# FFN second layer recast with stationary expert weights, bias applied on ScalarE, and the result transposed back on TensorE

A Trainium2 kernel in raw Bass, reviewed for correctness before it was run.

## The reference

~~~python
import numpy as np
import jax
import jax.numpy as jnp
def _softmax(x, axis=-1):
    return jax.nn.softmax(x, axis=axis)
def _gelu(x):
    return jax.nn.gelu(x, approximate=True)
def _silu(x):
    return jax.nn.silu(x)
def _sigmoid(x):
    return jax.nn.sigmoid(x)
def _layernorm(x, axis=-1, eps=1e-05):
    m = jnp.mean(x, axis=axis, keepdims=True)
    v = jnp.var(x, axis=axis, keepdims=True)
    return (x - m) / jnp.sqrt(v + eps)
def _scatter_add(tgt, idx, src, axis=0):
    return tgt.at[idx].add(src)
def _segment_sum(src, seg, n):
    return jax.ops.segment_sum(src, seg, n)
kernel_name = 'mk_metaformer_d1_conv_nhwc256_r2_c9ecb4'
def setup_inputs(seed: int=0):
    np.random.seed(seed)
    _w = jnp.asarray
    def _rec_inputs():
        import jax
        import jax.numpy as jnp
        _gk = jax.random.key(seed)
        x = -0.0003929 + 0.9999 * jax.random.normal(jax.random.fold_in(_gk, 1), (16, 32, 32, 128), jnp.float32)
        return x
    x = _rec_inputs()
    def _L0_conv_setup():
        import jax, jax.numpy as jnp
        import numpy as np
        from jax import lax
        EXPAND = 32
        CHANNELS = 128
        def _conv(A, W, padding):
            return lax.conv_general_dilated(A, W, (1, 1), padding, dimension_numbers=('NHWC', 'HWIO', 'NHWC'))
        key = jax.random.key(seed)
        ks = jax.random.split(key, 7)
        x = jax.random.normal(ks[0], (16, 32, 32, 128), dtype=jnp.float32)
        s = 0.05
        w1 = jax.random.normal(ks[1], (1, 1, CHANNELS, EXPAND), dtype=jnp.float32) * s
        b1 = jax.random.normal(ks[2], (1, 1, 1, EXPAND), dtype=jnp.float32) * s
        w2 = jax.random.normal(ks[3], (3, 3, CHANNELS, EXPAND), dtype=jnp.float32) * s
        b2 = jax.random.normal(ks[4], (1, 1, 1, EXPAND), dtype=jnp.float32) * s
        w3 = jax.random.normal(ks[5], (1, 1, CHANNELS, 1), dtype=jnp.float32) * s
        b3 = jax.random.normal(ks[6], (1, 1, 1, 1), dtype=jnp.float32) * s
        return {'x': x, 'w1': w1, 'b1': b1, 'w2': w2, 'b2': b2, 'w3': w3, 'b3': b3}
    _L0_conv_all = _L0_conv_setup()
    _L0_conv_in = {k: v for k, v in _L0_conv_all.items() if k in ('w1', 'b1', 'w2', 'b2', 'w3', 'b3')}
    del _L0_conv_all
    def _L0_ffn_setup():
        import jax, jax.numpy as jnp
        import numpy as np
        B, N, D = (16, 2048, 128)
        NUM_EXPERTS, TOP_K, HEADS = (4, 2, 4)
        N_EDGES = 524288
        LN_EPS = 1e-05
        def _layernorm(x, g, b):
            mu = x.mean(-1, keepdims=True)
            var = ((x - mu) ** 2).mean(-1, keepdims=True)
            return (x - mu) * jax.lax.rsqrt(var + LN_EPS) * g + b
        def _forward(x, edge_index, W_gat, att_src, att_dst, b_gat, ln_gamma, ln_beta, W1, b1, W2, b2):
            Bc, Nc, Dc = x.shape
            M = Bc * Nc
            x_flat = x.reshape(M, Dc)
            h = (x_flat @ W_gat).reshape(M, HEADS, NUM_EXPERTS)
            loops = jnp.arange(M, dtype=edge_index.dtype)
            src = jnp.concatenate([edge_index[0], loops])
            dst = jnp.concatenate([edge_index[1], loops])
            a_src = (h * att_src).sum(-1)
            a_dst = (h * att_dst).sum(-1)
            e = jax.nn.leaky_relu(a_src[src] + a_dst[dst], negative_slope=0.2)
            e_max = jax.ops.segment_max(e, dst, num_segments=M)
            ee = jnp.exp(e - e_max[dst])
            denom = jax.ops.segment_sum(ee, dst, num_segments=M)
            alpha = ee / (denom[dst] + 1e-16)
            msg = h[src] * alpha[:, :, None]
            agg = jax.ops.segment_sum(msg, dst, num_segments=M).reshape(M, HEADS * NUM_EXPERTS) + b_gat
            scores = _layernorm(agg, ln_gamma, ln_beta).reshape(M, HEADS, NUM_EXPERTS).mean(1)
            scores = scores.reshape(Bc, Nc, NUM_EXPERTS)
            topk_s, topk_i = jax.lax.top_k(scores, TOP_K)
            w = jax.nn.softmax(topk_s, axis=-1)
            out = jnp.zeros_like(x)
            for ei in range(NUM_EXPERTS):
                g = jnp.where(topk_i == ei, w, 0.0).sum(-1)
                hh = jax.nn.gelu(x @ W1[ei] + b1[ei], approximate=False)
                out = out + g[..., None] * (hh @ W2[ei] + b2[ei])
            return out
        key = jax.random.key(seed)
        ks = jax.random.split(key, 8)
        s = 0.05
        return {'x': jax.random.normal(ks[0], (B, N, D), jnp.float32), 'W_gat': jax.random.normal(ks[1], (D, HEADS * NUM_EXPERTS), jnp.float32) * s, 'att_src': jax.random.normal(ks[2], (HEADS, NUM_EXPERTS), jnp.float32) * s, 'att_dst': jax.random.normal(ks[3], (HEADS, NUM_EXPERTS), jnp.float32) * s, 'b_gat': jnp.zeros((HEADS * NUM_EXPERTS,), jnp.float32), 'ln_gamma': jnp.ones((HEADS * NUM_EXPERTS,), jnp.float32), 'ln_beta': jnp.zeros((HEADS * NUM_EXPERTS,), jnp.float32), 'W1': jax.random.normal(ks[4], (NUM_EXPERTS, D, 2 * D), jnp.float32) * s, 'b1': jnp.zeros((NUM_EXPERTS, 2 * D), jnp.float32), 'W2': jax.random.normal(ks[5], (NUM_EXPERTS, 2 * D, D), jnp.float32) * s, 'b2': jnp.zeros((NUM_EXPERTS, D), jnp.float32), 'edge_index': jax.random.randint(ks[6], (2, N_EDGES), 0, B * N, jnp.int32)}
    _L0_ffn_all = _L0_ffn_setup()
    _L0_ffn_in = {k: v for k, v in _L0_ffn_all.items() if k in ('W_gat', 'att_src', 'att_dst', 'b_gat', 'ln_gamma', 'ln_beta', 'W1', 'b1', 'W2', 'b2', 'edge_index')}
    del _L0_ffn_all
    return {'x': x, 'L0_conv_w1': _L0_conv_in['w1'], 'L0_conv_b1': _L0_conv_in['b1'], 'L0_conv_w2': _L0_conv_in['w2'], 'L0_conv_b2': _L0_conv_in['b2'], 'L0_conv_w3': _L0_conv_in['w3'], 'L0_conv_b3': _L0_conv_in['b3'], 'L0_ffn_W_gat': _L0_ffn_in['W_gat'], 'L0_ffn_att_src': _L0_ffn_in['att_src'], 'L0_ffn_att_dst': _L0_ffn_in['att_dst'], 'L0_ffn_b_gat': _L0_ffn_in['b_gat'], 'L0_ffn_ln_gamma': _L0_ffn_in['ln_gamma'], 'L0_ffn_ln_beta': _L0_ffn_in['ln_beta'], 'L0_ffn_W1': _L0_ffn_in['W1'], 'L0_ffn_b1': _L0_ffn_in['b1'], 'L0_ffn_W2': _L0_ffn_in['W2'], 'L0_ffn_b2': _L0_ffn_in['b2'], 'L0_ffn_edge_index': _L0_ffn_in['edge_index']}
def reference(x, L0_conv_w1, L0_conv_b1, L0_conv_w2, L0_conv_b2, L0_conv_w3, L0_conv_b3, L0_ffn_W_gat, L0_ffn_att_src, L0_ffn_att_dst, L0_ffn_b_gat, L0_ffn_ln_gamma, L0_ffn_ln_beta, L0_ffn_W1, L0_ffn_b1, L0_ffn_W2, L0_ffn_b2, L0_ffn_edge_index):
    import jax
    import jax.numpy as jnp
    def _L0_conv_ref(x, w1, b1, w2, b2, w3, b3):
        import jax, jax.numpy as jnp
        import numpy as np
        from jax import lax
        EXPAND = 32
        CHANNELS = 128
        def _conv(A, W, padding):
            return lax.conv_general_dilated(A, W, (1, 1), padding, dimension_numbers=('NHWC', 'HWIO', 'NHWC'))
        depth_batch = CHANNELS // EXPAND
        def step1(A, i):
            Z = _conv(A, w1, 'VALID') + b1
            A = lax.dynamic_update_slice(A, Z, (0, 0, 0, i * EXPAND))
            return (A, None)
        def step2(A, i):
            Z = _conv(A, w2, 'SAME') + b2
            A = lax.dynamic_update_slice(A, Z, (0, 0, 0, i * EXPAND))
            return (A, None)
        def step3(A, i):
            Z = _conv(A, w3, 'VALID') + b3
            A = lax.dynamic_update_slice(A, Z, (0, 0, 0, i))
            return (A, None)
        A = x
        A, _ = lax.scan(step1, A, jnp.arange(depth_batch))
        A = jax.nn.relu(A)
        A, _ = lax.scan(step2, A, jnp.arange(depth_batch))
        A = jax.nn.relu(A)
        A, _ = lax.scan(step3, A, jnp.arange(CHANNELS))
        return A + x
    def _L0_ffn_ref(x, W_gat, att_src, att_dst, b_gat, ln_gamma, ln_beta, W1, b1, W2, b2, edge_index):
        import jax, jax.numpy as jnp
        import numpy as np
        B, N, D = (16, 2048, 128)
        NUM_EXPERTS, TOP_K, HEADS = (4, 2, 4)
        N_EDGES = 524288
        LN_EPS = 1e-05
        def _layernorm(x, g, b):
            mu = x.mean(-1, keepdims=True)
            var = ((x - mu) ** 2).mean(-1, keepdims=True)
            return (x - mu) * jax.lax.rsqrt(var + LN_EPS) * g + b
        def _forward(x, edge_index, W_gat, att_src, att_dst, b_gat, ln_gamma, ln_beta, W1, b1, W2, b2):
            Bc, Nc, Dc = x.shape
            M = Bc * Nc
            x_flat = x.reshape(M, Dc)
            h = (x_flat @ W_gat).reshape(M, HEADS, NUM_EXPERTS)
            loops = jnp.arange(M, dtype=edge_index.dtype)
            src = jnp.concatenate([edge_index[0], loops])
            dst = jnp.concatenate([edge_index[1], loops])
            a_src = (h * att_src).sum(-1)
            a_dst = (h * att_dst).sum(-1)
            e = jax.nn.leaky_relu(a_src[src] + a_dst[dst], negative_slope=0.2)
            e_max = jax.ops.segment_max(e, dst, num_segments=M)
            ee = jnp.exp(e - e_max[dst])
            denom = jax.ops.segment_sum(ee, dst, num_segments=M)
            alpha = ee / (denom[dst] + 1e-16)
            msg = h[src] * alpha[:, :, None]
            agg = jax.ops.segment_sum(msg, dst, num_segments=M).reshape(M, HEADS * NUM_EXPERTS) + b_gat
            scores = _layernorm(agg, ln_gamma, ln_beta).reshape(M, HEADS, NUM_EXPERTS).mean(1)
            scores = scores.reshape(Bc, Nc, NUM_EXPERTS)
            topk_s, topk_i = jax.lax.top_k(scores, TOP_K)
            w = jax.nn.softmax(topk_s, axis=-1)
            out = jnp.zeros_like(x)
            for ei in range(NUM_EXPERTS):
                g = jnp.where(topk_i == ei, w, 0.0).sum(-1)
                hh = jax.nn.gelu(x @ W1[ei] + b1[ei], approximate=False)
                out = out + g[..., None] * (hh @ W2[ei] + b2[ei])
            return out
        return _forward(x, edge_index, W_gat, att_src, att_dst, b_gat, ln_gamma, ln_beta, W1, b1, W2, b2)
    def _gn(v, G=32, eps=1e-05):
        B_, H_, W_, C_ = v.shape
        g = v.reshape(B_, H_, W_, G, C_ // G)
        m = jnp.mean(g, axis=(1, 2, 4), keepdims=True)
        s = jnp.var(g, axis=(1, 2, 4), keepdims=True)
        return ((g - m) / jnp.sqrt(s + eps)).reshape(v.shape)
    def _ln_c(v, eps=1e-06):
        m = jnp.mean(v, axis=-1, keepdims=True)
        s = jnp.var(v, axis=-1, keepdims=True)
        return (v - m) / jnp.sqrt(s + eps)
    def _ln_t(v, eps=1e-05):
        m = jnp.mean(v, axis=-1, keepdims=True)
        s = jnp.var(v, axis=-1, keepdims=True)
        return (v - m) / jnp.sqrt(s + eps)
    def _to_tokens(v):
        B_, H_, W_, C_ = v.shape
        return v.reshape(B_, H_ * W_, C_)
    def _from_tokens(t, like):
        return t.reshape(like.shape)
    x = x + _L0_conv_ref(_ln_c(x), L0_conv_w1, L0_conv_b1, L0_conv_w2, L0_conv_b2, L0_conv_w3, L0_conv_b3)
    t = _to_tokens(x)
    t = t + _L0_ffn_ref(_ln_t(t), L0_ffn_W_gat, L0_ffn_att_src, L0_ffn_att_dst, L0_ffn_b_gat, L0_ffn_ln_gamma, L0_ffn_ln_beta, L0_ffn_W1, L0_ffn_b1, L0_ffn_W2, L0_ffn_b2, L0_ffn_edge_index)
    x = _from_tokens(t, x)
    return x
_drawn_inputs = setup_inputs
def setup_inputs(seed=0):
    import zlib
    import numpy as np
    out = dict(_drawn_inputs(seed))
    spreads = {'L0_ffn_b_gat': (0.0, 0.1),
     'L0_ffn_ln_gamma': (1.0, 0.2),
     'L0_ffn_ln_beta': (0.0, 0.309),
     'L0_ffn_b1': (0.0, 0.471),
     'L0_ffn_b2': (0.0, 0.1)}
    factors = {'L0_conv_b2': 4.194, 'L0_ffn_att_src': 5.257, 'L0_ffn_att_dst': 7.69}
    for name, (base, spread) in spreads.items():
        noise = np.random.default_rng([zlib.crc32(name.encode()), seed]).standard_normal(out[name].shape)
        drawn = base * np.exp(spread * noise) if base else spread * noise
        out[name] = jnp.asarray(drawn.astype(out[name].dtype))
    for name, factor in factors.items():
        out[name] = (out[name] * factor).astype(out[name].dtype)
    return out
~~~

## The kernel before

This version passed the check below.

Parts that the change does not touch are left out, as marked.

~~~python
from contextlib import ExitStack
from itertools import chain, islice
import concourse.bass as bass
from concourse import mybir
F32, I32, U32, BF16 = mybir.dt.float32, mybir.dt.int32, mybir.dt.uint32, mybir.dt.bfloat16
ALU, ACT, AX = mybir.AluOpType, mybir.ActivationFunctionType, mybir.AxisListType
P = 128
N_IMG, IMG_H, IMG_W, C = 16, 32, 32, 128
M = N_IMG * IMG_H * IMG_W
E = 524288
HEADS, EXPERTS = 4, 4
HE = HEADS * EXPERTS
HID = 2 * C
GROUPS, IMGS = 4, 4
TILES = IMGS * IMG_H * IMG_W // P
CHUNK = 512
CHUNKS = TILES * P // CHUNK
TPC = CHUNK // P
PADH, PADW = IMG_H + 2, IMG_W + 2
QUAD = 32
TAPS = [(dy, dx) for dy in range(3) for dx in range(3)]
FFN_CHUNKS = M // CHUNK
ROW = E // P
LISTS = 2
HALF = ROW // 2
LROW = 9 * P
LIST = P * LROW
REST = ROW - LISTS * LROW
REST_KEYS = P * REST
TAIL = HALF - LROW
PICK = LROW - TAIL
SRC_BITS = 14
KEY_BIAS = 512
REAL_END, VALID_END = M, 2 * M
BLOCKS = LROW // P
LEVELS = 7
BANK_T = 3
EVACS = BLOCKS // BANK_T
STRIDE = 64
PIVOTS = LROW // STRIDE
SHARE = 8
SPAN = 3
WINDOW = SPAN * STRIDE
GROUPS_OF_NODES = 2 * P // SHARE
WIN_COLS = 8
WIN_BUFS, PAIR_J = 3, 2
PIV_BATCH = 3
PIV_BATCHES = PIVOTS // PIV_BATCH
WIN_BATCHES = GROUPS_OF_NODES // WIN_COLS
RUN = 64
WIDTH = HEADS + HE
COLS = BLOCKS
PER_TRIP = COLS * P
TRIPS = P
FIRST_TRIPS = 5
MID_TRIPS = 42
EARLY_TRIPS = 54
MIDDLE = EARLY_TRIPS + 1
SPREAD_TRIPS = 60
ALL_TRIPS = MIDDLE + SPREAD_TRIPS
SPARE = TRIPS + 1
PAY_ROWS = (SPARE + ALL_TRIPS) * PER_TRIP
SLOTS = 24
NODES = 4
NODE_GROUPS = P // NODES
RING = 4
WIDE = RING * NODES
SUPERS = [list(range(n, n + RING)) for n in range(0, NODE_GROUPS - RING, RING)] + [[28, 29], [30], [31]]
TERMS = SLOTS + 1
PASSES = NODE_GROUPS
NEG = -1e30
STEP3_FILL = ((0, 0, 0, 0, 0, 0, 0, 0), (2, 4, 2, 0, 0, 0, 0, 0), (2, 4, 2, 0, 0, 0, 0, 0), (2, 2, 2, 2, 0, 0, 0, 0))
NORM_FILL = ((0, 2, 0, 2, 0, 2, 2, 0), (0, 0, 0, 3, 3, 3, 3, 4), (0, 0, 0, 3, 3, 3, 3, 4), (0, 0, 0, 0, 0, 2, 3, 3))
NORM_ORDER = tuple((kind, g, c) for kind, g in ((1, 0), (1, 1), (1, 2), (2, 0), (1, 3), (2, 1), (2, 2), (2, 3))
                   for c in range(CHUNKS))
STEPS_AFTER = ((0, 2, 1, 1, 1, 2, 1, 0), (0, 4, 1, 1, 1, 4, 1, 0), (0, 4, 0, 4, 0, 4, 0, 0), (0, 1, 1, 1, 1, 1, 1, 0))
AHEAD, COUNTING = 14, 2
FIRST_CHUNKS = AHEAD + COUNTING
ROUND_MAGIC = 12582912.0
def trips_before(n):
    return MIDDLE + (SPREAD_TRIPS * (n + 1) >> 5)
def issued_before(n):
    ahead = lambda i: min(ALL_TRIPS, trips_before(i) + 1) if i >= 0 else MIDDLE
    return ahead(n) - ahead(n - 1)
def key_bits_as_float(j):
    import numpy as np
    return float(np.array((j + KEY_BIAS) << SRC_BITS, np.int32).view(np.float32))
def program(nc, x, w1, b1, w2, b2, w3, b3, w_gat, att_src, att_dst, b_gat, ln_gamma, ln_beta,
            ffn_w1, ffn_b1, ffn_w2, ffn_b2, edge_index, out):
    ctx = ExitStack()
    with ctx:
        def sb(name, shape, dt=F32):
            return ctx.enter_context(nc.sbuf_tensor(name, shape, dt))
        def ps(name, shape, dt=F32):
            return ctx.enter_context(nc.psum_tensor(name, shape, dt))
        def sem(name):
            return ctx.enter_context(nc.semaphore(name))
        def bc(ap, axis, shape):
            return ap.unsqueeze(axis).to_broadcast(shape)
        x1_dram = nc.dram_tensor("x1_dram", [M, C], F32).ap()
        node_dram = nc.dram_tensor("node_dram", [M, WIDTH], F32).ap()
        adst_dram = nc.dram_tensor("adst_dram", [M, HEADS], F32).ap()
        keys_dram = nc.dram_tensor("keys_dram0", [LIST + WINDOW], F32).ap()
        rest_dram = nc.dram_tensor("rest_dram", [REST_KEYS + LIST + WINDOW], F32).ap()
        list_dram = [keys_dram, rest_dram[REST_KEYS:REST_KEYS + LIST + WINDOW]]
        ye_dram = nc.dram_tensor("ye_dram", [FFN_CHUNKS, P, TPC * CHUNK], F32).ap()
        payload = nc.dram_tensor("payload", [PAY_ROWS, WIDTH], F32).ap()
        KA, KB, KC = sb("KA", [P, ROW]), sb("KB", [P, ROW]), sb("KC", [P, ROW])
        XT = sb("XT", [P, M + IMGS * PADH * PADW - TILES * C])
        XG = sb("XG", [P, TILES * C])
        ARENA_A = sb("ARENA_A", [P, IMGS * PADH * PADW])
        ARENA_D = sb("ARENA_D", [P, IMGS * PADH * PADW])
        ARENA_Y = sb("ARENA_Y", [P, 4 * CHUNK])
# ... lines 114 to 125 left out
        Y = [ARENA_Y[:, i * CHUNK:(i + 1) * CHUNK].rearrange("p (t c) -> p t c", c=C) for i in range(2)]
        YT = [ARENA_Y[:, (2 + i) * CHUNK:(3 + i) * CHUNK] for i in range(2)]
        HH = ARENA_A[:, 0:8 * CHUNK].rearrange("p (m n) -> p m n", n=CHUNK)
        YE = [ARENA_D[:, h * 2048:(h + 1) * 2048].rearrange("p (t n) -> p t n", n=CHUNK) for h in range(2)]
# ... lines 130 to 158 left out
        hot_lo = [k[:, PIV_BATCH * 2 * P:].rearrange("p (t n) -> p t n", n=P) for k in hots]
        win_at = KC[:, 872:872 + GROUPS_OF_NODES]
        found = KC[:, 904:904 + WIN_COLS * SHARE].rearrange("p (c j) -> p c j", j=SHARE)
        end_keys = KB[0:1, LROW:LROW + WINDOW]
        down_iota = sb("down_iota", [P, P])
        ident, ones = sb("ident", [P, P]), sb("ones", [P, P])
        before = sb("before", [P, P])
        signs, part_i = sb("signs", [P, 9]), sb("part_i", [P, 1], I32)
        sign_bits = sb("sign_bits", [P, 8], I32)
        cw1, cw1_blocks = sb("cw1", [P, QUAD]), sb("cw1_blocks", [QUAD, 4, QUAD])
        comp, comp_d = (KC[0:QUAD, i * 1024:i * 1024 + 4 * (P + 4)].rearrange("p (i n) -> p i n", i=4) for i in range(2))
        w3_row, rec_a, rec_b = (KC[:, 2048 + i * P:2048 + (i + 1) * P] for i in range(3))
        E1, e1_bias = sb("E1", [P, P]), sb("e1_bias", [P, 1])
        cw2, cb2 = sb("cw2", [P, 9, QUAD]), sb("cb2", [P, 1])
        w3_col, b3_in = sb("w3_col", [P, 1]), sb("b3_in", [3, P])
        T3, b3_row = sb("T3", [P, P]), sb("b3_row", [3, P])
        node_w = sb("node_w", [P, 2 * HEADS + HE])
        att, att_w = sb("att", [P, 2, HE]), sb("att_w", [P, 2, HE])
        W1, b1c = sb("W1", [P, EXPERTS, HID]), sb("b1c", [P, 8])
        W2, b2r = sb("W2", [P, 8, C]), sb("b2r", [3, EXPERTS * C])
        b3_parts, b2_parts, ones_parts = (sb(n, [3, w], BF16) for n, w in (("b3_parts", P), ("b2_parts", EXPERTS * C), ("ones_parts", P)))
        bn = sb("bn", [P, TILES, 6])
        mean_var1, mean_var2 = (sb(f"mean_var{k}", [P, TILES, 2]) for k in (1, 2))
        std1, std2 = (sb(f"std{k}", [P, TILES]) for k in (1, 2))
        scale1, scale1x, shift1 = ([sb(f"{n}{h}", [P, TILES]) for h in range(2)] for n in ("scale1", "scale1x", "shift1"))
        scale2, shift2 = sb("scale2", [P, TILES]), sb("shift2", [P, TILES])
        node_out = sb("node_out", [P, TILES, 2 * HEADS + HE])
        key_counts, key_totals = sb("key_counts", [P, 2 * LISTS]), sb("key_totals", [P, 2 * LISTS])
        counts_f, counts_i = sb("counts_f", [1, 8]), sb("counts_i", [1, 8], I32)
        iota_i, iota_f = sb("iota_i", [P, 2 * P], I32), sb("iota_f", [P, 2 * P])
        piv_i, piv_f = sb("piv_i", [P, 3, PIVOTS], I32), sb("piv_f", [P, 2, PIVOTS])
        hist = sb("hist", [P, 2, P])
        counted = hist[:, :, :].rearrange("p g l -> p (g l)")
        cum = KC[:, 616:616 + 2 * P].rearrange("p (g l) -> p g l", l=P)
        hist_tot, hist_off = sb("hist_tot", [P, 2]), sb("hist_off", [P, 2])
        win_i, thresholds = sb("win_i", [P, 2 * P], I32), sb("thresholds", [P, 2 * P])
        last_degree, max_deg = sb("last_degree", [P, P]), sb("max_deg", [P, 1])
        src_buf = sb("src_buf", [P, COLS], I32)
        row_buf = [KC[:, at:at + COLS * WIDTH].rearrange("p (t f) -> p t f", f=WIDTH) for at in (0, 180)]
        late_buf = KC[:, 2400:2400 + COLS * WIDTH].rearrange("p (t f) -> p t f", f=WIDTH)
        last_row = sb("last_row", [P, WIDTH])
# ... lines 200 to 216 left out
        TA = [ps(f"TA{i}", [P, CHUNK]) for i in range(2)]
        MB = [ps(f"MB{i}", [P, CHUNK]) for i in range(2)]
        Z = ps("Z", [P, 2, CHUNK])
        hidden_out = ps("hidden_out", [P, 2, CHUNK])
        PF = [hidden_out[:, i, :] for i in range(2)]
        H = MB[0][:, 0:2 * P].rearrange("p (g l) -> p g l", l=P)
        PO = TA[1]
        limits_p = MB[1][:, 0:2 * P]
        a_dst, run_max = (k[:, :].rearrange("p (l g) -> p l g", g=HEADS) for k in MB)
        exp_out = TA[0][:, 0:NODES * TERMS * HEADS]
        exps = exp_out.rearrange("p (c k g) -> p c k g", c=NODES, g=HEADS)
        unused = TA[1][:, 0:NODES * SLOTS].rearrange("p (c k) -> p c k", k=SLOTS)
        def conv_out(i):
            return hidden_out if i % 2 else Z
        names = """weights_in consts edges_in comp_pe comp_dve
            var1_ready std1_ready norm1_ready var2_ready std2_ready norm2_ready y_ready xres_ready yt_ready yt_out step1_ready a1_out
            conv_stage rewritten relu_out step3_ready x1_ready node_ready node_out_done node_stored adst_stored
            zeros_stored hid_ready hid_out exp_ready exp_out
            dve_chain split_done
            bias_ready rows_sorted rest_placed keys_transposed keys_evacuated keys_stored sources_ready
            hot_ready hist_done hist_tot_ready offsets_ready spread_ready spread_t window_rounds_ready
            starts_ready end_keys_ready end_keys_stored
            boundary_ready max_deg_ready max_deg_t rounds_ready
            extra_idx_ready extra_e_ready extra_e_exp extra_chain rest_stored
            rest_in rest_idx_ready rest_row_in rest_args rest_exps rest_used rest_chain rest_steps_ready
            gpsimd_turns nodes_in init_args init_exps vector_turns sync_turns
            degree_ready starts_turned catch_up_ready slot_idx_ready e_ready e_exp
            score_var score_std logits_ready logits_exp init_done""".split()
        S = {n: sem(n) for n in names}
        x_in, x1_stored = ([sem(f"{n}{g}") for g in range(GROUPS)] for n in ("x_in", "x1_stored"))
        extra_gathered = [sem(f"extra_gathered{t}") for t in range(NODES)]
        rows_gathered, rows_stored = ([sem(f"{n}{h}") for h in range(2)] for n in ("rows_gathered", "rows_stored"))
# ... lines 249 to 271 left out
        N_WEIGHTS = 24
        NORMS = len(NORM_ORDER)
# ... lines 274 to 289 left out
        def store_keys(eng, a):
            eng.wait_ge(S["rows_sorted"], a + 1)
            eng.dma_start(list_dram[a][0:LIST].rearrange("(p f) -> p f", p=P), half(KA, a)
                          ).then_inc(S["keys_stored"], 16)
        def runs_before(h, done):
            return (done + 1 - h) // 2
        @block.sync
        def _(sp):
            def move_x(g, rows, sem_, store):
                per = TILES // len(x_parts[g])
                for k, part in enumerate(x_parts[g]):
                    there = rows[:, k * per:(k + 1) * per, :]
                    here = part.rearrange("p (t c) -> p t c", c=C)
                    sp.dma_start(*((there, here) if store else (here, there))).then_inc(sem_[g], 16)
            move_x(0, x_groups[0], x_in, False)
            loads = [
                (cw1[:, :], w1.rearrange("a b c n -> (a b c) n")),
                (cw1_blocks[:, :, :], w1.rearrange("a b (j k) n -> k (a b j) n", k=QUAD)),
                (comp[:, 0, P:P + 1], b1.rearrange("a b c n -> n (a b c)")),
                (cw2[:, :, :], w2.rearrange("a b c n -> c (a b) n")),
            ] + [(cb2[QUAD * q:QUAD * (q + 1), :], b2.rearrange("a b c n -> n (a b c)")) for q in range(4)] + [
                (w3_row, w3.rearrange("a b c n -> (a b n) c").to_broadcast([P, P])),
                (w3_col[:, :], w3.rearrange("a b c n -> c (a b n)")),
                (b3_in[:, 0:1], b3.rearrange("a b c n -> (a b c) n").to_broadcast([3, 1])),
                (node_w[:, HEADS:HEADS + HE], w_gat),
                (att[:, 0, :], att_src.rearrange("a b -> (a b)").unsqueeze(0).to_broadcast([P, HE])),
                (att[:, 1, :], att_dst.rearrange("a b -> (a b)").unsqueeze(0).to_broadcast([P, HE])),
                (W1[:, :, :], ffn_w1.rearrange("e k n -> k e n")),
                (b1c[:, :], ffn_b1.rearrange("e (m p) -> p (e m)", p=P)),
                (W2[:, 0:4, :], ffn_w2[0:2].rearrange("e (k p) n -> p (e k) n", p=P)),
                (W2[:, 4:8, :], ffn_w2[2:4].rearrange("e (k p) n -> p (e k) n", p=P)),
                (b2r[:, 0:2 * C], ffn_b2[0:2].rearrange("e n -> (e n)").unsqueeze(0).to_broadcast([3, 2 * C])),
                (b2r[:, 2 * C:], ffn_b2[2:4].rearrange("e n -> (e n)").unsqueeze(0).to_broadcast([3, 2 * C])),
            ] + [(gat_par[:, i, :], a.unsqueeze(0).to_broadcast([P, HE]))
                 for i, a in enumerate((b_gat, ln_gamma, ln_beta))]
            for dst, src in loads:
                sp.dma_start(dst, src, allow_slow_non_contiguous=True).then_inc(S["weights_in"], 16)
            assert len(loads) == N_WEIGHTS - 1
            edge_rows = edge_index.rearrange("a (p f) -> a p f", p=P)
            sp.dma_start(KA[:, :].bitcast(I32), edge_rows[0]).then_inc(S["edges_in"], 16)
            sp.dma_start(KB[:, :].bitcast(I32), edge_rows[1]).then_inc(S["edges_in"], 16)
            for g in (1, 2):
                move_x(g, x_groups[g], x_in, False)
            sp.wait_ge(S["consts"], 1)
            sp.dma_start(payload[0:LIST].rearrange("(a p b) f -> p a (b f)", p=P, b=P),
                         bc(zeros, 1, [P, LIST // (P * P), P * WIDTH])).then_inc(S["zeros_stored"], 16)
            sp.dma_start(payload[LIST:LIST + SLOTS], zeros[0:SLOTS, 0:WIDTH]).then_inc(S["zeros_stored"], 16)
            for g in range(GROUPS):
                sp.wait_ge(S["x1_ready"], CHUNKS * (g + 1))
                move_x(g, x1_groups[g], x1_stored, True)
                if g == 0:
                    sp.wait_ge(S["split_done"], 1)
# ... lines 342 to 349 left out
            def store_rows(trip, beside=0):
                done = trip - (trip >= MIDDLE)
                h = done % 2
                sp.wait_ge(rows_gathered[h], (done // 2 + 1) * (16 * COLS))
                sp.dma_start(payload_cols[beside + trip], row_buf[h][:, :, :]).then_inc(rows_stored[h], 16)
            sp.wait_ge(S["end_keys_ready"], 1)
# ... lines 356 to 362 left out
                sp.wait_ge(late_gathered, (i + 1) * (16 * COLS))
                waited()
                sp.dma_start(payload_cols[i + EARLY_TRIPS], late_buf[:, :, :]).then_inc(late_stored, 16)
            beside = sp.value_load(counts_i[0:1, 5:6], min_val=0, max_val=SPARE)
            trips = iter(range(MIDDLE, ALL_TRIPS))
            for n in range(NODE_GROUPS):
                sg, k = n // RING, n % RING
                for trip in islice(trips, issued_before(n)):
                    store_rows(trip, beside)
                if k == RING - 2:
                    if n < RING:
                        sp.wait_ge(S["init_done"], 1)
                        sp.wait_ge(S["hid_ready"], 8 * FIRST_CHUNKS)
                    for j in range(RING):
                        if sg:
                            sp.wait_ge(tail_out[j], sg * 16)
                        sp.wait_ge(ye_stored[j % 2], sg * (8 * RING) + 16 * (j // 2 + 1))
                        sp.dma_start(tail_x[j], x1_chunks[sg * RING + j]).then_inc(tail_in[j], 16)
                        sp.dma_start(ye_in[j], ye_dram[sg * RING + j]).then_inc(tail_in[j], 16)
            for h in range(2):
                sp.wait_ge(rows_stored[h], runs_before(h, ALL_TRIPS - 1) * 16)
        @block.gpsimd
        def _(pool):
            pool.memset(zeros, 0.0).then_inc(S["consts"], 1)
            pool.memset(ident[:, :], 0.0).then_inc(S["consts"], 1)
            pool.memset(before[:, :], 1.0).then_inc(S["consts"], 1)
            pool.wait_ge(S["consts"], 3)
            pool.affine_select(out=ident[:, :], in_=ident[:, :], compare_op=ALU.not_equal, fill=1.0,
                               base=0, pattern=[[-1, P]], channel_multiplier=1).then_inc(S["consts"], 1)
            pool.affine_select(out=before[:, :], in_=before[:, :], compare_op=ALU.is_gt, fill=0.0,
# ... lines 393 to 401 left out
            def gather_rows(trip):
                done = trip - (trip >= MIDDLE)
                h = done % 2
                if done >= 2:
                    pool.wait_ge(rows_stored[h], done // 2 * 16)
                for t in range(COLS):
                    col = trip * COLS + t
# ... lines 409 to 412 left out
            def gather_late_rows(i):
                col = pool.snap((i + EARLY_TRIPS) * COLS)
                pool.wait_ge(late_stored, 16 + i * 16)
                settled(pool)
                pool.tensor_copy(src_buf[:, :], KB[:, bass.ds(col, COLS)].bitcast(I32)).then_inc(late_copied, 1)
                pool.wait_ge(late_copied, i + 1)
                settled(pool)
# ... lines 420 to 436 left out
            def gather_windows(a):
                pool.wait_ge(S["end_keys_stored"], 16 * LISTS)
                pool.wait_ge(S["keys_stored"], 16 * (a + 1))
                with pool.Fori(0, window_rounds(pool, a)) as r:
                    pool.wait_ge(win_idx_ready[a], r + 1)
                    for n, b in enumerate(win_batches(a)):
                        pool.wait_ge(windows_counted[a], r * len(win_batches(a)) + n + 1)
                        settled(pool)
                        for k in range(WIN_COLS):
                            col = b * WIN_COLS + k
                            pool.indirect_dma_start(
                                windows[n % WIN_BUFS][:, k, :], None, key_windows[a],
                                bass.IndirectOffsetOnAxis(ap=win_i[:, col:col + 1], axis=0)).then_inc(win_in[a][b], 16)
            pool.wait_ge(S["sources_ready"], 1)
            pool.wait_ge(S["node_stored"], 16 * GROUPS)
            for trip in range(FIRST_TRIPS):
# ... lines 453 to 495 left out
        def _(pe):
            pe.wait_ge(S["consts"], 10)
            pe.wait_ge(S["weights_in"], 16 * (N_WEIGHTS - 1))
            pe.transpose(TA[0][0:QUAD, 0:P], cw1[:, :], ident[:, :]).then_inc(S["comp_pe"], 1)
            for i in range(3):
                pe.wait_ge(S["comp_dve"], 2 + 2 * i)
                pe.matmul(TA[1][0:QUAD, 0:P + 1], cw1_blocks[:, i, :], comp_d[:, i, 0:P + 1],
                          start=True, stop=True).then_inc(S["comp_pe"], 1)
            pe.wait_ge(S["comp_dve"], 7)
            for i in range(4):
# ... lines 506 to 523 left out
            def use_chunk(n):
# ... lines 525 to 527 left out
                if kind == 1:
                    bank = next_bank((kind, g, c), S["a1_out"], j + 1)
                    pe.matmul(bank[:, :], E1[:, :], YT[n % 2], start=True, stop=True).then_inc(S["step1_ready"], 1)
                else:
                    bank = next_bank((kind, g, c), S["node_out_done"], j + 1)
# ... lines 533 to 578 left out
                        last_chunk()
                    for c in islice(chunks, STEP3_FILL[g][place]):
                        step3(g - 1, c)
                    norm_chunks(NORM_FILL[g][place])
                if g == 0:
                    last_chunk()
            last_chunk()
            for c in range(CHUNKS):
                step3(GROUPS - 1, c)
            norm_chunks(CHUNKS)
            last_chunk()
            def experts(n):
                for m in range(8):
                    pe.wait_ge(S["hid_out"], n * 8 + m + 1)
                    pe.matmul(PF[m % 2][:, :], W1[:, m // 2, (m % 2) * P:(m % 2) * P + P],
                              XT[:, n * CHUNK:(n + 1) * CHUNK], start=True, stop=True).then_inc(S["hid_ready"], 1)
                pe.wait_ge(S["hid_out"], n * 8 + 10)
                for t in range(TPC):
                    pe.wait_ge(S["exp_out"], n * TPC + t + 1)
                    pe.matmul(Z[:, t % 2, :], ones_parts[:, :], b2_parts[:, :], start=True, stop=False, skip_group_check=True)
                    for x_ in range(EXPERTS):
                        for kk in range(2):
                            last = pe.matmul(Z[:, t % 2, x_ * C:(x_ + 1) * C], HH[:, 2 * x_ + kk, t * P:(t + 1) * P],
                                             W2[:, 2 * x_ + kk, :], start=False, stop=True, skip_group_check=True)
                    last.then_inc(S["exp_ready"], 1)
            pe.wait_ge(S["yt_out"], NORMS)
            pe.wait_ge(S["bias_ready"], 1)
            pe.wait_ge(S["rows_sorted"], 1)
            for n in range(EVACS):
                if n >= 2:
                    pe.wait_ge(S["keys_evacuated"], n - 1)
                for q in range(BANK_T):
                    last = pe.transpose(TA[n % 2][:, q * P:(q + 1) * P], key_cols[:, BANK_T * n + q, :], ident[:, :])
                last.then_inc(S["keys_transposed"], 1)
            pe.wait_ge(S["node_out_done"], CHUNKS * GROUPS)
            for a in range(LISTS):
                pe.wait_ge(S["rows_sorted"], a + 1)
                for b in range(PIV_BATCHES):
                    n = a * PIV_BATCHES + b
# ... lines 618 to 631 left out
                pe.wait_ge(S["spread_ready"], a + 1)
                pe.transpose(PO[0:1, 0:P], max_deg[:, 0:1], ident[:, :]).then_inc(S["spread_t"], 1)
                for n in range(*((0, FIRST_CHUNKS - COUNTING), (FIRST_CHUNKS - COUNTING, FIRST_CHUNKS))[a]):
                    experts(n)
# ... lines 636 to 642 left out
            pe.transpose(TA[0][:, P:2 * P], degree[:, 0, :], ident[:, :])
            pe.transpose(TA[1][:, 0:P], degree[:, 1, :], ident[:, :]).then_inc(S["starts_turned"], 1)
            pe.wait_ge(S["max_deg_ready"], 1)
            pe.transpose(PO[0:1, 2 * P:3 * P], hist_tot[:, 0:1], ident[:, :])
            pe.transpose(PO[0:1, 3 * P:], hist_tot[:, 1:2], ident[:, :]).then_inc(S["max_deg_t"], 1)
            for n in range(FIRST_CHUNKS, FFN_CHUNKS):
                experts(n)
        @block.scalar
        def _(act):
            act.wait_ge(S["consts"], 10)
            def norm(n):
                kind, g, c = NORM_ORDER[n]
                act.wait_ge(S["norm1_ready" if kind == 1 else "norm2_ready"], g + 1)
                if n >= 2:
                    act.wait_ge(S["yt_ready"], n - 1)
# ... lines 658 to 682 left out
            def chunk_out(n):
# ... lines 684 to 686 left out
                if kind == 1:
# ... lines 688 to 691 left out
                    act.activation(A1[g][:, c // 2, r0:r0 + IMG_H // 2, 1:1 + IMG_W],
                                   bank[:, :].rearrange("p (a b) -> p a b", b=IMG_W),
                                   ACT.Relu, bias=e1_bias[:, :]).then_inc(S["a1_out"], 1)
                else:
                    act.wait_ge(S["node_ready"], j + 1)
# ... lines 697 to 708 left out
            def rewrite(g, i):
                act.wait_ge(S["conv_stage"], g * 4 + i + 1)
                for q in range(IMGS):
                    act.activation(A1[g][QUAD * i:QUAD * (i + 1), q, 1:1 + IMG_H, 1:1 + IMG_W],
                                   conv_out(i)[QUAD * q:QUAD * (q + 1), :, :].rearrange("p h (a b) -> p (h a) b", b=IMG_W),
                                   ACT.Identity, bias=cb2[QUAD * q:QUAD * (q + 1), :]).then_inc(S["rewritten"], 1)
            def relu(g, i):
                act.wait_ge(S["conv_stage"], g * 4 + i + 1)
# ... lines 717 to 720 left out
                for q in range(IMGS):
                    act.activation(relu_of[g][QUAD * i:QUAD * (i + 1), q * IMG_H * IMG_W:(q + 1) * IMG_H * IMG_W],
                                   conv_out(i)[QUAD * q:QUAD * (q + 1), :, :].rearrange("p h n -> p (h n)"),
                                   ACT.Relu, bias=cb2[QUAD * q:QUAD * (q + 1), :]).then_inc(S["relu_out"], 1)
            copied, out = iter(range(NORMS)), iter(range(NORMS))
            def norm_chunks(count):
# ... lines 727 to 763 left out
                    if i == 0 and 1 <= g < 3:
                        first_norms(1, g + 1)
                    if i == 1 and g:
                        root2(g - 1)
                    if i < 3:
                        norm_chunks(NORM_FILL[g][2 * i + 2])
            last_chunk()
            root2(GROUPS - 1)
            first_norms(2, GROUPS - 1)
            norm_chunks(CHUNKS)
            last_chunk()
            def hidden(n):
                for m in range(8):
                    act.wait_ge(S["hid_ready"], n * 8 + m + 1)
                    act.activation(HH[:, m, :], PF[m % 2][:, :], ACT.Gelu, bias=b1c[:, m:m + 1]
                                   ).then_inc(S["hid_out"], 1)
            def outputs(n):
                if n >= 2:
                    act.wait_ge(ye_stored[n % 2], 16 * (n // 2))
                for t in range(TPC):
                    act.wait_ge(S["exp_ready"], n * TPC + t + 1)
                    act.activation(YE[n % 2][:, t, :], Z[:, t % 2, :], ACT.Copy).then_inc(S["exp_out"], 1)
                act.wait_ge(S["exp_out"], 2 + (n + 1) * TPC)
                act.dma_start(ye_dram[n], YE[n % 2].rearrange("p t n -> p (t n)")).then_inc(ye_stored[n % 2], 16)
            def evacuate_keys():
                for n in range(EVACS):
                    act.wait_ge(S["keys_transposed"], n + 1)
                    k = BANK_T * n
                    act.activation(keys_t[:, k:k + BANK_T, :],
                                   TA[n % 2][:, 0:BANK_T * P].rearrange("p (q c) -> p q c", c=P),
                                   ACT.Copy).then_inc(S["keys_evacuated"], 1)
            def store_rest():
                act.wait_ge(S["rest_placed"], 1)
                act.dma_start(rest_dram[0:REST_KEYS].rearrange("(p f) -> p f", p=P), KA[:, LISTS * LROW:]
                              ).then_inc(S["rest_stored"], 16)
# ... lines 799 to 814 left out
            act.dma_start(a_dst_in, adst_dram.rearrange("(l p) f -> p l f", p=P)).then_inc(S["nodes_in"], 16)
            act.dma_start(last_row[:, :], node_dram[M - 1:M, :].to_broadcast([P, WIDTH])).then_inc(S["nodes_in"], 16)
            act.wait_ge(S["init_args"], 1)
            act.activation(tmp_a, tmp_a, ACT.Exp)
# ... lines 819 to 854 left out
        def _(dve):
# ... lines 856 to 863 left out
            def token_stats(g):
                dve.wait_ge(x_in[g], 16 * len(x_parts[g]))
                for t in range(TILES):
                    last = dve.bn_stats(bn[:, t, :], x_tile(g, t))
# ... lines 868 to 892 left out
            def residual(g):
# ... lines 894 to 903 left out
                variances(mean_var2, std2, 1e-5, "var2_ready")
            def split_bias(parts, bias, rest, places):
                width = bias.shape[1]
                pieces = [places[:, k * width // 2:(k + 1) * width // 2].bitcast(BF16) for k in range(3)]
# ... lines 908 to 915 left out
            def small_weights():
# ... lines 917 to 919 left out
                for i in range(3):
                    dve.wait_ge(S["comp_dve"], 1 + 2 * i)
                    link(cp(comp_d[:, i, 0:P + 1], comp[:, i, 0:P + 1]))
                    blk = comp_d[:, i, QUAD * i:QUAD * (i + 1)]
                    tt(blk, blk, ident[0:QUAD, 0:QUAD], ALU.subtract).then_inc(S["comp_dve"], 1)
                    dve.wait_ge(S["comp_pe"], 2 + i)
                    tt(comp[:, i + 1, 0:P + 1], comp[:, i, 0:P + 1], TA[1][0:QUAD, 0:P + 1], ALU.add
# ... lines 927 to 947 left out
            def make_keys():
# ... lines 949 to 966 left out
                yield
            def exchange(src, dst, run, stride, n, down=False):
                if 2 * run <= n:
                    def part(b, d, h):
# ... lines 971 to 1147 left out
            sort_steps(18)
            scales1(3)
            sort_steps(7)
            residual(1)
            sort_steps(20)
            scales2(1)
            sort_steps(30)
            residual(2)
            sort_steps(4)
            scales2(2)
            sort_steps(9)
            residual(3)
            split_bias(b2_parts[:, :], b2r[:, :], KC[0:3, LROW:LROW + CHUNK], KB[0:3, LROW:LROW + 3 * CHUNK // 2])
            dve.sem_inc(S["bias_ready"], 1)
            scales2(3)
            sort_steps(ROW)
            link(cp(iota_f[:, :], iota_i[:, :]))
            link(ts(thresholds[:, :].bitcast(I32), win_i[:, :], SRC_BITS, None, ALU.logical_shift_left))
            shared = lambda ap: ap.rearrange("p (c j) -> p c j", j=SHARE)
            def sources():
                dve.wait_ge(S["keys_evacuated"], EVACS)
                k = half(KB, 0).bitcast(I32)
                ts(k, k, (1 << SRC_BITS) - 1, None, ALU.bitwise_and).then_inc(S["sources_ready"], 1)
            def count_keys(a):
                for k, end in ((2 * a, REAL_END), (2 * a + 1, VALID_END)):
                    last = ts(KB[:, HALF + 256:HALF + 256 + LROW], half(KA, a), key_bits_as_float(end), 0.0,
                              ALU.is_lt, ALU.add, accum_out=key_counts[:, k:k + 1])
                    link(last)
            def measure_rest():
                blocks = lambda b: b.rearrange("p (k j) -> p k j", j=P)
                flags = KB[:, HALF + 256:]
                link(ts(flags, KA[:, LISTS * LROW:], key_bits_as_float(VALID_END), None, ALU.is_lt))
                link(tt(blocks(flags), blocks(flags), bc(down_iota[:, :], 1, [P, REST // P, P]), ALU.mult))
# ... lines 1181 to 1188 left out
            def find_starts(a):
# ... lines 1190 to 1199 left out
                for g in range(GROUPS):
                    dve.wait_ge(x1_stored[g], 16 * len(x_parts[g]))
                dve.wait_ge(S["y_ready"], NORMS)
                for b in range(PIV_BATCHES):
# ... lines 1204 to 1227 left out
                link(tt(win_i[:, used], shared(win_f)[:, used, SHARE - 1], first_win[:, used], ALU.subtract))
                red(max_deg[:, :], win_i[:, used], AX.X, ALU.max).then_inc(S["spread_ready"], 1)
                dve.wait_ge(S["spread_ready"], a + 1)
                ts(win_i[:, 0:GROUPS_OF_NODES], win_at, float(window_base[a]), None, ALU.add).then_inc(win_idx_ready[a], 1)
# ... lines 1232 to 1241 left out
                WINDOW_OPS = len(batches) * (2 * SHARE // PAIR_J + 1) + 2
                with dve.Fori(0, window_rounds(dve, a)) as r:
                    done = [0]
                    def window_link(ins):
                        done[0] += 1
                        ins.then_inc(window_chain[a], 1)
                        dve.wait_ge(window_chain[a], r * WINDOW_OPS + done[0])
                    for n, b in enumerate(batches):
                        dve.wait_ge(win_in[a][b], (r + 1) * (16 * WIN_COLS))
# ... lines 1251 to 1294 left out
            tt(degree[:, 1, :], degree[:, 1, :], degree[:, 3, :], ALU.add).then_inc(S["degree_ready"], 1)
            red(hist_tot[:, 0:1], degree[:, 0, :], AX.X, ALU.max).then_inc(S["max_deg_ready"], 1)
            dve.wait_ge(S["max_deg_t"], 1)
            rounds = counts_f[0:1, 4:6]
# ... lines 1299 to 1379 left out
            dve.wait_ge(S["rest_stored"], 16)
            dve.wait_ge(S["keys_stored"], 16 * LISTS)
            dve.sem_inc(S["rest_used"], 1)
            REST_OPS = 19
            with dve.Fori(0, rest_steps(dve)) as i:
                done = [0]
                def rest_link(ins):
                    done[0] += 1
                    ins.then_inc(S["rest_chain"], 1)
                    dve.wait_ge(S["rest_chain"], i * REST_OPS + done[0])
                dve.wait_ge(S["rest_in"], (i + 1) * 16)
                waits_done()
# ... lines 1392 to 1420 left out
            EXTRA_OPS = 10
            with dve.Fori(0, extra_list_steps(dve)) as i:
                done = [0]
                def extra_link(ins):
                    done[0] += 1
                    ins.then_inc(S["extra_chain"], 1)
                    dve.wait_ge(S["extra_chain"], i * EXTRA_OPS + done[0])
                these = bass.ds((i & (PASSES - 1)) * NODES, NODES)
                cols = bass.ds((i & (NODE_GROUPS - 1)) * NODES, NODES)
# ... lines 1430 to 1443 left out
            for sg, groups in enumerate(SUPERS):
# ... lines 1445 to 1479 left out
                link(red(top, score, AX.X, ALU.max))
                tt(weight, score, per_node(top, EXPERTS), ALU.subtract).then_inc(S["logits_ready"], 1)
                square = [P, wide, EXPERTS, EXPERTS]
                pairs = lambda ap: ap.rearrange("p c (i j) -> p c i j", j=EXPERTS)
# ... lines 1484 to 1505 left out
_INS = ['x', 'L0_conv_w1', 'L0_conv_b1', 'L0_conv_w2', 'L0_conv_b2', 'L0_conv_w3', 'L0_conv_b3', 'L0_ffn_W_gat',
        'L0_ffn_att_src', 'L0_ffn_att_dst', 'L0_ffn_b_gat', 'L0_ffn_ln_gamma', 'L0_ffn_ln_beta', 'L0_ffn_W1',
        'L0_ffn_b1', 'L0_ffn_W2', 'L0_ffn_b2', 'L0_ffn_edge_index']
def kernel(**inputs):
# ... lines 1510 to 1515 left out
    for name in _INS:
        a = _np.ascontiguousarray(inputs[name])
        arrays[f"in_{name}_dram"] = a
        args.append(nc.dram_tensor(f"in_{name}_dram", a.shape, _mybir.dt.from_np(a.dtype), kind="ExternalInput").ap())
    out = nc.dram_tensor("out_dram", (16, 32, 32, 128), _mybir.dt.float32, kind="ExternalOutput").ap()
# ... lines 1521 to 1524 left out
~~~

## The change

The second FFN layer now keeps W2 stationary and streams 512 tokens of hidden activations. Each expert's output lands as channels by tokens in the two PF banks, interleaved with first-layer passes through a `LAYERS` schedule. ScalarE adds b2 as a per-partition bias while evacuating into the expert's spent `HH` block, and TensorE transposes those blocks into `Z` in the old token-major layout. The three-way bf16 split of b2, its ones-row matmul and the `bias_ready` semaphore are no longer needed.

~~~diff
--- before.py
+++ after.py
@@ -75,8 +75,9 @@
                    for c in range(CHUNKS))
 STEPS_AFTER = ((0, 2, 1, 1, 1, 2, 1, 0), (0, 4, 1, 1, 1, 4, 1, 0), (0, 4, 0, 4, 0, 4, 0, 0), (0, 1, 1, 1, 1, 1, 1, 0))
 AHEAD, COUNTING = 14, 2
 FIRST_CHUNKS = AHEAD + COUNTING
+LAYERS = [(1, 0), (1, 1), (1, 2), (2, 0), (1, 3), (1, 4), (2, 1), (1, 5), (1, 6), (2, 2), (1, 7), (2, 3)]
 ROUND_MAGIC = 12582912.0
 def trips_before(n):
     return MIDDLE + (SPREAD_TRIPS * (n + 1) >> 5)
 def issued_before(n):
@@ -174,10 +175,10 @@
         T3, b3_row = sb("T3", [P, P]), sb("b3_row", [3, P])
         node_w = sb("node_w", [P, 2 * HEADS + HE])
         att, att_w = sb("att", [P, 2, HE]), sb("att_w", [P, 2, HE])
         W1, b1c = sb("W1", [P, EXPERTS, HID]), sb("b1c", [P, 8])
-        W2, b2r = sb("W2", [P, 8, C]), sb("b2r", [3, EXPERTS * C])
-        b3_parts, b2_parts, ones_parts = (sb(n, [3, w], BF16) for n, w in (("b3_parts", P), ("b2_parts", EXPERTS * C), ("ones_parts", P)))
+        W2, b2c = sb("W2", [P, 8, C]), sb("b2c", [P, EXPERTS])
+        b3_parts, ones_parts = (sb(n, [3, P], BF16) for n in ("b3_parts", "ones_parts"))
         bn = sb("bn", [P, TILES, 6])
         mean_var1, mean_var2 = (sb(f"mean_var{k}", [P, TILES, 2]) for k in (1, 2))
         std1, std2 = (sb(f"std{k}", [P, TILES]) for k in (1, 2))
         scale1, scale1x, shift1 = ([sb(f"{n}{h}", [P, TILES]) for h in range(2)] for n in ("scale1", "scale1x", "shift1"))
@@ -232,9 +233,9 @@
             var1_ready std1_ready norm1_ready var2_ready std2_ready norm2_ready y_ready xres_ready yt_ready yt_out step1_ready a1_out
             conv_stage rewritten relu_out step3_ready x1_ready node_ready node_out_done node_stored adst_stored
             zeros_stored hid_ready hid_out exp_ready exp_out
             dve_chain split_done
-            bias_ready rows_sorted rest_placed keys_transposed keys_evacuated keys_stored sources_ready
+            rows_sorted rest_placed keys_transposed keys_evacuated keys_stored sources_ready
             hot_ready hist_done hist_tot_ready offsets_ready spread_ready spread_t window_rounds_ready
             starts_ready end_keys_ready end_keys_stored
             boundary_ready max_deg_ready max_deg_t rounds_ready
             extra_idx_ready extra_e_ready extra_e_exp extra_chain rest_stored
@@ -317,10 +318,10 @@
                 (W1[:, :, :], ffn_w1.rearrange("e k n -> k e n")),
                 (b1c[:, :], ffn_b1.rearrange("e (m p) -> p (e m)", p=P)),
                 (W2[:, 0:4, :], ffn_w2[0:2].rearrange("e (k p) n -> p (e k) n", p=P)),
                 (W2[:, 4:8, :], ffn_w2[2:4].rearrange("e (k p) n -> p (e k) n", p=P)),
-                (b2r[:, 0:2 * C], ffn_b2[0:2].rearrange("e n -> (e n)").unsqueeze(0).to_broadcast([3, 2 * C])),
-                (b2r[:, 2 * C:], ffn_b2[2:4].rearrange("e n -> (e n)").unsqueeze(0).to_broadcast([3, 2 * C])),
+                (b2c[:, 0:2], ffn_b2[0:2].rearrange("e p -> p e")),
+                (b2c[:, 2:4], ffn_b2[2:4].rearrange("e p -> p e")),
             ] + [(gat_par[:, i, :], a.unsqueeze(0).to_broadcast([P, HE]))
                  for i, a in enumerate((b_gat, ln_gamma, ln_beta))]
             for dst, src in loads:
                 sp.dma_start(dst, src, allow_slow_non_contiguous=True).then_inc(S["weights_in"], 16)
@@ -371,9 +372,9 @@
                     store_rows(trip, beside)
                 if k == RING - 2:
                     if n < RING:
                         sp.wait_ge(S["init_done"], 1)
-                        sp.wait_ge(S["hid_ready"], 8 * FIRST_CHUNKS)
+                        sp.wait_ge(S["hid_ready"], len(LAYERS) * FIRST_CHUNKS)
                     for j in range(RING):
                         if sg:
                             sp.wait_ge(tail_out[j], sg * 16)
                         sp.wait_ge(ye_stored[j % 2], sg * (8 * RING) + 16 * (j // 2 + 1))
@@ -587,23 +588,27 @@
                 step3(GROUPS - 1, c)
             norm_chunks(CHUNKS)
             last_chunk()
             def experts(n):
-                for m in range(8):
-                    pe.wait_ge(S["hid_out"], n * 8 + m + 1)
-                    pe.matmul(PF[m % 2][:, :], W1[:, m // 2, (m % 2) * P:(m % 2) * P + P],
-                              XT[:, n * CHUNK:(n + 1) * CHUNK], start=True, stop=True).then_inc(S["hid_ready"], 1)
-                pe.wait_ge(S["hid_out"], n * 8 + 10)
+                done = n * len(LAYERS)
+                for i, (layer, m) in enumerate(LAYERS):
+                    if layer == 1:
+                        pe.wait_ge(S["hid_out"], done + i + 1)
+                        last = pe.matmul(PF[i % 2][:, :], W1[:, m // 2, (m % 2) * P:(m % 2) * P + P],
+                                         XT[:, n * CHUNK:(n + 1) * CHUNK], start=True, stop=True)
+                    else:
+                        pe.wait_ge(S["hid_out"], done + max(i, LAYERS.index((1, 2 * m + 1)) + 2) + 1)
+                        for kk in range(2):
+                            last = pe.matmul(PF[i % 2][:, :], W2[:, 2 * m + kk, :], HH[:, 2 * m + kk, :],
+                                             start=kk == 0, stop=kk == 1)
+                    last.then_inc(S["hid_ready"], 1)
+                pe.wait_ge(S["hid_out"], done + len(LAYERS) + 2)
                 for t in range(TPC):
                     pe.wait_ge(S["exp_out"], n * TPC + t + 1)
-                    pe.matmul(Z[:, t % 2, :], ones_parts[:, :], b2_parts[:, :], start=True, stop=False, skip_group_check=True)
                     for x_ in range(EXPERTS):
-                        for kk in range(2):
-                            last = pe.matmul(Z[:, t % 2, x_ * C:(x_ + 1) * C], HH[:, 2 * x_ + kk, t * P:(t + 1) * P],
-                                             W2[:, 2 * x_ + kk, :], start=False, stop=True, skip_group_check=True)
+                        last = pe.transpose(Z[:, t % 2, x_ * C:(x_ + 1) * C], HH[:, 2 * x_, t * P:(t + 1) * P], ident[:, :])
                     last.then_inc(S["exp_ready"], 1)
             pe.wait_ge(S["yt_out"], NORMS)
-            pe.wait_ge(S["bias_ready"], 1)
             pe.wait_ge(S["rows_sorted"], 1)
             for n in range(EVACS):
                 if n >= 2:
                     pe.wait_ge(S["keys_evacuated"], n - 1)
@@ -772,12 +777,16 @@
             first_norms(2, GROUPS - 1)
             norm_chunks(CHUNKS)
             last_chunk()
             def hidden(n):
-                for m in range(8):
-                    act.wait_ge(S["hid_ready"], n * 8 + m + 1)
-                    act.activation(HH[:, m, :], PF[m % 2][:, :], ACT.Gelu, bias=b1c[:, m:m + 1]
-                                   ).then_inc(S["hid_out"], 1)
+                for i, (layer, m) in enumerate(LAYERS):
+                    act.wait_ge(S["hid_ready"], n * len(LAYERS) + i + 1)
+                    if layer == 1:
+                        act.activation(HH[:, m, :], PF[i % 2][:, :], ACT.Gelu, bias=b1c[:, m:m + 1]
+                                       ).then_inc(S["hid_out"], 1)
+                    else:
+                        act.activation(HH[:, 2 * m, :], PF[i % 2][:, :], ACT.Identity, bias=b2c[:, m:m + 1]
+                                       ).then_inc(S["hid_out"], 1)
             def outputs(n):
                 if n >= 2:
                     act.wait_ge(ye_stored[n % 2], 16 * (n // 2))
                 for t in range(TPC):
@@ -1156,10 +1165,8 @@
             sort_steps(4)
             scales2(2)
             sort_steps(9)
             residual(3)
-            split_bias(b2_parts[:, :], b2r[:, :], KC[0:3, LROW:LROW + CHUNK], KB[0:3, LROW:LROW + 3 * CHUNK // 2])
-            dve.sem_inc(S["bias_ready"], 1)
             scales2(3)
             sort_steps(ROW)
             link(cp(iota_f[:, :], iota_i[:, :]))
             link(ts(thresholds[:, :].bitcast(I32), win_i[:, :], SRC_BITS, None, ALU.logical_shift_left))
~~~

## The check

The check is the build for the chip, then a run in the instruction-level simulator with its race detector on. The run must end, and the outputs must be finite and agree with the reference within bounds. The ways it can end:

A. it passes
B. a data race: two accesses to the same memory (SBUF, PSUM or DRAM) that nothing orders, a PSUM bank conflict among them
C. a semaphore race: a wait that different increments can meet, or an increment or clear that is not ordered with a wait and can change what the wait sees
D. deadlock or hang: instructions wait on each other for ever, whether the build finds the cycle, the simulator stops, or the run times out
E. NaN or inf turns up in an output or on the way
F. wrong values: finite, but they differ from the reference by more than the check allows
G. a read of memory that was never written or still holds another tile's data, or an access out of bounds
H. the build refuses the kernel: no space, an operand or instruction that the hardware rules do not allow, or a check of the builder such as low-precision accumulation
I. the chip stops the program with an error

## The review, before the run

**PF banks (TensorE writes, ScalarE reads).** The old final wait `n * 8 + 10` shows that `hid_out` starts with two free credits. Pass i now waits `done + i + 1`, so evacuations through i-2 are finished, and i-2 is the last user of `PF[i % 2]`. `LAYERS` has 12 entries, an even number, so bank parity carries across chunks. ScalarE walks the same list and waits `n * len(LAYERS) + i + 1`. Both sides count 12 per chunk, with one `then_inc` per pass. A layer-2 pair increments only on the kk=1 matmul.

**Layer 2 reading HH.** The wait is `done + max(i, LAYERS.index((1, 2 * m + 1)) + 2) + 1`.
- m=0: index 1, i=3, max 3. Two evacuations are done, covering HH 0 and 1.
- m=1: index 4, i=6, max 6. Passes 0..4 are done.
- m=2: index 7, i=9, max 9. Passes 0..7 are done.
- m=3: index 10, i=11, max 12. Passes 0..10 are done, so HH 7 is written. Plain `i` would have been one short here.

No pass waits on an evacuation that comes after itself, so there is no cycle.

**Overwriting HH[:, 2m].** ScalarE writes it after `hid_ready` from the kk=1 matmul. The kk=0 read of the same block is earlier on TensorE, and the PSUM page of the Trainium skill says matmuls complete in program order. The two ScalarE writes of one block are ordered through TensorE. No later layer-1 pass of the chunk writes that index.

**Transposes.** They wait `done + len(LAYERS) + 2`, which means all 12 evacuations. They use the unchanged `exp_out` credits for `Z[:, t % 2]`. `outputs(n)` still waits for every `exp_ready`, whose producer is now the last transpose, so the next chunk's HH writes follow all reads. Odd blocks are released by the layer-2 `hid_ready`. Four fp32 transposes share a bank without accumulating, as the key transposes in `TA` already do.

**Layouts.** `W2[:, 2 * m + kk, :]` is hidden by channel for expert m, and `HH[:, 2 * m + kk, :]` is hidden by token. Their product is channel by token, so `b2c[:, m:m + 1]` is the right per-partition bias. The transpose gives tokens on partitions and channel columns at `x_ * C`, the layout `YE` had before. Everything is fp32, and each output is one 512-column bank.

**Weights.** The two b2 loads are replaced one for one, so the list still has 23 entries and the assertion holds. TensorE waits for all 23. ScalarE reads `b2c` only after a `hid_ready` that follows that wait. The strided source resembles the existing `b1c` load, under `allow_slow_non_contiguous=True`.

**Removed split_bias.** `b3_parts` and `ones_parts` keep their shapes. TensorE still waits for `rows_sorted`. VectorE now goes from `residual(3)` straight to `scales2(3)`. Its inputs should be ordered by the var2/std2 round trip through ScalarE, and the removed block exchanged nothing with ScalarE.

**SyncE reuse of early buffers.** The wait becomes `len(LAYERS) * FIRST_CHUNKS`, 192, so all XT reads of chunks 0..15 are done. TensorE reaches that count without the tail.

**Numerics.** b2 is added in fp32 on ScalarE instead of as bf16 pieces, and the transpose is already trusted for sort keys. `Identity` with a pointer bias is already used in `rewrite`.

**Least trusted.** The omitted lines could hold another `hid_ready` or `hid_out` threshold written as a multiple of 8, which would now release early. The diff updates every visible one, including the distant SyncE wait. The bodies of `residual` and `scales2` are also unseen.

Chances: A 88%, B 4%, C 1%, D 2%, E 0.5%, F 2.5%, G 1%, H 1%, I 0%.

Forecast: A

## The result

The version passed the check. It also gave the right result on a Trainium2 chip.

## Which parts matter

Each of these was run through the same check:

- the change without its part at lines 375 to 375 (from `sp.wait_ge(S["hid_ready"], 8 * FIRST_CHUNKS)`) of the kernel before: passed the check

## Why

The version passed the check and gave the right result on the chip. The one other run of the change, with the old line 375 restored, also passed. The orderings below follow from the printed code, and each slip described is not run.

**PF banks.** `LAYERS` has twelve entries, and each adds one to `hid_ready` and one to `hid_out`. The final wait, `done + len(LAYERS) + 2`, shows that `hid_out` starts two ahead; the line that does so is left out. TensorE's wait `done + i + 1` on a first-layer pass therefore means that passes up to i-2 are evacuated, and pass i-2 is the last user of `PF[i % 2]`. Twelve is even, so the parity carries over to the next chunk. An odd number of passes would have put the last pass of one chunk and the first of the next in the same bank, one pass apart. This wait alone would not cover that, though the transposes' wait for all evacuations of the chunk, which stands between the two passes on TensorE, would.

**Second layer reading HH.** The wait is `done + max(i, LAYERS.index((1, 2 * m + 1)) + 2) + 1`. For experts 0, 1 and 2 both arguments of `max` agree: 3, 6 and 9. For expert 3, i is 11 but `LAYERS.index((1, 7))` is 10, so the maximum is 12 and passes 0 to 10 are evacuated. With plain `i`, only passes 0 to 9 would be. `HH[:, 7, :]` is written in pass 10, so the kk=1 matmul would read it unordered.

**ScalarE overwriting HH[:, 2 * m, :].** It waits for `hid_ready`, which `last.then_inc` raises on the kk=1 matmul. The kk=0 matmul, which reads the overwritten block, comes earlier on TensorE. By the Trainium skill's "PSUM — Partial Sum Buffer", matmuls complete in program order, so that read is over. An increment on the kk=0 matmul instead would have left kk=1 outside the count.

**Transposes and the next chunk.** TensorE waits for all twelve evacuations before it transposes `HH[:, 2 * x_, ...]`. The next chunk's first `hid_ready` comes from a matmul behind those transposes in TensorE's order, so ScalarE cannot overwrite the blocks early. `Z[:, t % 2, ...]` keeps its old `exp_out` wait, and `exp_ready` sits on the last of the four transposes.

**Numbers.** `start=kk == 0, stop=kk == 1` keeps both halves of an expert's hidden dimension; `start=True` on both would keep only the second. The product is channels by tokens, so `b2c[:, m:m + 1]` is a per-partition bias, and the transpose restores the token-major layout at `x_ * C`.

**The SyncE wait.** Twelve per chunk over sixteen chunks gives 192. The old 128 is reached after ten chunks and eight passes of the eleventh, yet it passed too. So the raise to 192 is not what makes this version pass.

The printed code suggests one cover. TensorE raises `max_deg_t` only after `experts` of the first sixteen chunks, VectorE waits for it, and SyncE waits for `init_done`. The line that raises `init_done` and the addresses of `tail_x` and `ye_in` are left out, so the evidence does not settle whether that order covers the reuse or whether the memory does not overlap.

## On a chip

The chip run gave the right result, so little is left open for these inputs. The skill's PSUM page says that two engines on one bank and quadrant at once raise an error and can return wrong data. The `hid_out`, `hid_ready`, `exp_out` and `exp_ready` waits in the code are what keep TensorE and ScalarE apart there, whatever the timing.

## The review in hindsight

The forecast was right. The step that most needed numbers was the count for expert 3, "Plain `i` would have been one short here". The bank parity over twelve passes was also right, though at the chunk boundary the transposes' wait for all evacuations already orders the banks.

Two points could be tighter. For the next chunk's HH writes the review leaned on `outputs(n)` waiting for every `exp_ready`, which needs the calling order on ScalarE. The printed TensorE order already suffices: the next chunk's `hid_ready` increments stand behind the transposes.

The review also named as the least trusted place a leftover threshold in multiples of 8 "which would now release early". The run with exactly such a threshold, `8 * FIRST_CHUNKS` on SyncE, passed. Where different increments cannot meet the wait, as with TensorE's own ordered `hid_ready` increments here, a count that is met earlier is a fault only if nothing else orders the same reuse. The review credited the 192 with ordering the XT reads without asking what `init_done`, waited for on the line before, already implied.

## What to carry to other kernels

When a change alters how often a semaphore rises per loop trip, recompute every wait on it with numbers, including those on distant engines, and recheck bank parity across trips. For a consumer that needs two products, work out the wait for each trip, since one of them can need a higher count than its own position gives. Before calling a stale threshold a fault, look for other waits that order the same reuse, and correct the threshold all the same: here the old threshold passed as well, for a reason that the printed code does not settle.
